# A change to a kernel

A Trainium2 kernel in raw Bass. Each change is traced through the code before it is run; then its result is given, and at the end why.

## The inputs

From the reference program:

~~~python
kernel_name = 'mk_macaron_d2_jaxref_r8_7617b0'
~~~

The reference program's inputs, by name, type and shape:

~~~text
L0_attn_x: float32 [4, 1024, 256]
L0_attn_wq: float32 [256, 256]
L0_attn_wk: float32 [256, 256]
L0_attn_wv: float32 [256, 256]
L0_attn_wo: float32 [256, 256]
L0_ffn_wq_gate: int32 [704, 256]
L0_ffn_s_gate: float32 [704]
L0_ffn_wq_up: int32 [704, 256]
L0_ffn_s_up: float32 [704]
L0_ffn_wq_down: int32 [256, 704]
L0_ffn_s_down: float32 [256]
L1_attn_W_qkv: float32 [256, 768]
L1_attn_W_o: float32 [256, 256]
L1_ffn_w_norm: float32 [256]
L1_ffn_w_router: float32 [256, 32]
L1_ffn_w_gate: float32 [32, 256, 176]
L1_ffn_w_up: float32 [32, 256, 176]
L1_ffn_w_down: float32 [32, 176, 256]
L1_ffn_sw_gate: float32 [256, 704]
L1_ffn_sw_up: float32 [256, 704]
L1_ffn_sw_down: float32 [704, 256]
L1_ffn_w_shared_gate: float32 [256, 1]
~~~

## The kernel

This version passes the check below. Parts that the changes do not touch are left out, as marked.

~~~python
from contextlib import ExitStack
import concourse.bass as bass
from concourse import mybir
import numpy as np
F32 = mybir.dt.float32
BF16 = mybir.dt.bfloat16
F16 = mybir.dt.float16
I32 = mybir.dt.int32
U32 = mybir.dt.uint32
ALU = mybir.AluOpType
ACT = mybir.ActivationFunctionType
AX = mybir.AxisListType
P = 128
B, T, D = 4, 1024, 256
# ... lines 15 to 18 left out
NH, HD = 16, 16
# ... lines 20 to 32 left out
VW = 32
ROPE = HD // 2
LIFT = 1024.0
START = 1
CONST = {}
_at = 0
for _name, _w in (("ident", P), ("tri", P), ("mask_qk", P), ("mask_kq", P), ("expert", NE), ("token", NT),
                  ("slopes", NH * 6), ("kbase", TPB * 3), ("kpos", 3), ("rope", TPB * 2 * ROPE), ("slot", NE)):
# ... lines 41 to 45 left out
def constants():
# ... lines 47 to 58 left out
    slopes = (2.0 ** (-8.0 / np.arange(1, NH + 1, dtype=np.float32))).astype(np.float32)
# ... lines 60 to 67 left out
    inv = (1.0 / 10000.0 ** (np.arange(0, HD, 2, dtype=np.float32) / np.float32(HD))).astype(np.float32)
# ... lines 69 to 113 left out
def prepare_phase(core):
    nc, dram = core.nc, core.dram
    with ExitStack() as ctx:
# ... lines 117 to 129 left out
        c_in, q_in, s_in, w_in, x_in = sem("p_c_in"), sem("p_q_in"), sem("p_s_in", 0), sem("p_w_in"), sem("p_x_in")
        deq, turned, kept, stat = sem("p_deq"), sem("p_turned"), sem("p_kept"), sem("p_stat")
# ... lines 132 to 150 left out
        with nc.Block() as block:
            @block.sync
            def _(sp):
# ... lines 154 to 159 left out
                for w, name in enumerate(("L0_attn_wq", "L0_attn_wk", "L0_attn_wv", "L0_attn_wo")):
                    sp.dma_start(wn[:, w], dram[name].rearrange("(m p) d -> p m d", p=P)).then_inc(w_in, 16)
# ... lines 162 to 172 left out
            def _(act):
# ... lines 174 to 176 left out
                for n in range(1, len(jobs) // 4, 2):
                    act.wait_ge(turned, START + n + 1)
# ... lines 179 to 183 left out
            def _(dve):
# ... lines 185 to 201 left out
                for n in range(0, len(jobs) // 4, 2):
                    dve.wait_ge(turned, START + n + 1)
# ... lines 204 to 215 left out
            def _(pe):
                pe.wait_ge(c_in, START + 16)
                for n in range(len(jobs) // 4):
                    if 4 * n < nq:
                        pe.wait_ge(deq, START + 2 * FB + KC)
                    else:
                        pe.wait_ge(w_in, START + 16 * 4)
# ... lines 223 to 228 left out
                    last.then_inc(turned, 1)
def ffn0_phase(core, tag):
    nc = core.nc
    with ExitStack() as ctx:
# ... lines 233 to 249 left out
        root, scales = sem(tag + "root"), sem(tag + "scales")
        normed, turned, xh_ready, xT_ready = (sem(tag + n) for n in ("normed", "turned", "xh_ready", "xT_ready"))
# ... lines 252 to 255 left out
        with nc.Block() as block:
            @block.tensor
            def _(pe):
                def turn(c):
                    for i in range(CT):
                        pe.wait_ge(normed, START + c * CT + i + 1)
# ... lines 262 to 267 left out
                        last.then_inc(turned, 1)
# ... lines 269 to 305 left out
            def _(act):
                nc.scalar.activation(core.rstd[:], core.mv[:, :, 1], ACT.Sqrt, bias=core.eps[:, 0:1]).then_inc(root, 1)
                def keep_xT(c, s):
                    for b in range(2):
                        act.wait_ge(turned, START + c * CT + 2 * b + 2)
# ... lines 311 to 328 left out
            def _(dve):
                dve.wait_ge(root, START + 1)
                nc.vector.reciprocal(core.rstd[:], core.rstd[:]).then_inc(scales, 1)
                dve.wait_ge(scales, START + 1)
                nc.vector.tensor_scalar(core.rstd[:], core.rstd[:], LIFT, None, ALU.mult).then_inc(scales, 1)
                dve.wait_ge(scales, START + 2)
                def means(c):
                    dve.wait_ge(normed, START + c * CT)
# ... lines 337 to 342 left out
                def normalise(c, i):
                    t = c * CT + i
                    if not (isinstance(c, int) and c == 0):
                        dve.wait_ge(turned, START + (c - 1) * CT + i + 1)
                    dve.wait_ge(meaned, START + (c + 1) * 3)
                    nc.vector.tensor_scalar(xn[:, i, :], at(core.x, t), mean[:, i:i + 1],
                                            col(core.rstd, t), ALU.subtract, ALU.mult).then_inc(normed, 1)
# ... lines 350 to 364 left out
                def residual(c, ahead):
                    seen = 0
                    for i in range(CT):
# ... lines 368 to 376 left out
                        dve.wait_ge(scales, START + 1)
# ... lines 378 to 407 left out
def mixture_dense_phase(core, tag, acc, load):
    nc, dram = core.nc, core.dram
    NR = NE + 1
    with ExitStack() as ctx:
# ... lines 412 to 420 left out
        both = sb(tag + "both", [P, NT])
# ... lines 422 to 427 left out
        ones = sb(tag + "ones", [P, P], BF16)
# ... lines 429 to 440 left out
        before_ = sb(tag + "before", [P, CT + 1, NE], BF16)
# ... lines 442 to 451 left out
        names = ("w_in root1 root2 scales setup tables normed xn_sent turned xT_ready logit_s gu silu_s h_s down_s x_done "
                 "acc_sent shifted exp_s route masked ranked dest_ready placed lg_kept ranks_used gated posted")
        (w_in, root1, root2, scales, setup, tables, normed, xn_sent, turned, xT_ready, logit_s, gu_ready, silu_ready,
# ... lines 455 to 459 left out
        with nc.Block() as block:
            @block.sync
            def _(sp):
                full = (FB - 1) * P
                if load:
                    sp.dma_start(core.wgT[:], dram["L1_ffn_sw_gate"].rearrange("(k p) f -> p k f", p=P)).then_inc(w_in, 16)
                    sp.dma_start(core.wuT[:], dram["L1_ffn_sw_up"].rearrange("(k p) f -> p k f", p=P)).then_inc(w_in, 16)
                    sp.dma_start(core.wdT[:, 0:FB - 1, :], dram["L1_ffn_sw_down"][0:full].rearrange("(j p) d -> p j d", p=P)).then_inc(w_in, 16)
                    sp.dma_start(core.wdT[0:hid(FB - 1), FB - 1, :], dram["L1_ffn_sw_down"][full:FF]).then_inc(w_in, 16)
                sp.dma_start(wr[:, :, 0:NE], dram["L1_ffn_w_router"].rearrange("(k p) e -> p k e", p=P)).then_inc(w_in, 16)
                sp.dma_start(wr[:, :, NE:NR], dram["L1_ffn_w_shared_gate"].rearrange("(k p) e -> p k e", p=P)).then_inc(w_in, 16)
                sp.dma_start(wn[:].rearrange("p (k a) -> p k a", a=1),
                             dram["L1_ffn_w_norm"].rearrange("(k p a) -> p k a", p=P, a=1)).then_inc(w_in, 16)
# ... lines 473 to 476 left out
                def send_xn(c):
                    sp.wait_ge(normed, START + (c + 1) * CT)
# ... lines 479 to 504 left out
            def _(pe):
                def turn(c):
                    for i in range(CT):
                        pe.wait_ge(normed, START + c * CT + i + 1)
# ... lines 509 to 513 left out
                        last.then_inc(turned, 1)
# ... lines 515 to 524 left out
                def rank(c):
                    pe.wait_ge(masked, START + c + 1)
                    for i in range(CT):
                        nc.tensor.matmul(ranks[:, i, :], tri[:], mask[:, i, :], start=True, stop=False)
                        last = nc.tensor.matmul(ranks[:, i, :], ones[:], before_[:, i, :], start=False, stop=True)
# ... lines 530 to 559 left out
                pe.wait_ge(w_in, START + 16 * (7 if load else 3))
# ... lines 561 to 568 left out
            def _(act):
                nc.scalar.activation(core.rstd[:], core.mv[:, :, 1], ACT.Sqrt, bias=core.eps[:, 0:1]).then_inc(root1, 1)
                act.wait_ge(scales, START + 3)
                nc.scalar.activation(both[:], tmp[:], ACT.Sqrt, bias=core.eps[:, 1:2]).then_inc(root2, 1)
                act.wait_ge(w_in, START + 16 * (7 if load else 3))
                def keep_xT(c, s):
                    for b in range(2):
                        act.wait_ge(turned, START + c * CT + 2 * b + 2)
# ... lines 577 to 603 left out
            def _(dve):
# ... lines 605 to 608 left out
                nc.vector.memset(ones[:], 1.0)
                nc.vector.tensor_copy(tri[:], core.const("tri")).then_inc(setup, 1)
                steps = 0
                def scale_step(instruction):
                    nonlocal steps
                    steps += 1
                    instruction.then_inc(scales, 1)
                    dve.wait_ge(scales, START + steps)
# ... lines 617 to 626 left out
                def normalise(c, i):
                    t = c * CT + i
                    if not (isinstance(c, int) and c == 0):
                        dve.wait_ge(turned, START + (c - 1) * CT + i + 1)
                        dve.wait_ge(xn_sent, START + c * 16)
                    nc.vector.tensor_scalar(xn[:, i, :], at(core.x, t), at(core.mv, t)[:, 0:1],
                                            col(both, t), ALU.subtract, ALU.mult).then_inc(normed, 1)
# ... lines 634 to 730 left out
def experts_phase(core, tag, acc):
    nc, dram = core.nc, core.dram
    with ExitStack() as ctx:
# ... lines 734 to 752 left out
        names = "small_in gidx_s turned xgT_s gu_s silu_s h_s h_turned hT_s dn_s y_s added posted"
        (small_in, gidx_s, turned, xgT_s, gu_s, silu_s, h_s, h_turned, hT_s, dn_s, y_s,
# ... lines 755 to 769 left out
        with nc.Block() as block:
# ... lines 771 to 811 left out
            def _(pe):
                def turn(it, e, s):
# ... lines 814 to 816 left out
                    last.then_inc(turned, 1)
# ... lines 818 to 852 left out
            def _(act):
                act.wait_ge(small_in, START + 32)
                def keep(e, s):
                    act.wait_ge(turned, START + e + 1)
# ... lines 857 to 910 left out
            @block.sync
            def _(sp):
                for b in range(B):
                    sp.dma_start(core.x[:, b * TPB:(b + 1) * TPB, :],
                                 acc[b * T:(b + 1) * T, :].rearrange("(i p) d -> p i d", p=P)).then_inc(back[b], 16)
            @block.vector
            def _(dve):
                for t in range(NT):
                    if t % TPB == 0:
                        dve.wait_ge(back[t // TPB], START + 16)
                    last = nc.vector.bn_stats(bn[:, t, :], core.x[:, t, :])
                last.then_inc(stats, 1)
                dve.wait_ge(stats, START + 1)
                for t in range(NT):
                    nc.vector.bn_aggr(core.mv[:, t, :], bn[:, t, :])
def spread(ap, axis, n):
    u = ap.unsqueeze(axis)
    shape = list(u.shape)
    shape[axis] = n
    return u.to_broadcast(shape)
def attention_phase(core, tag, second):
    nc, dram = core.nc, core.dram
    W = 6 * HD + (6 if second else 0)
    WM = W + 3
    GH = 4
    NG = NH // GH
    HALF = 512
    QH = T // HALF
    KPH = HALF // P
    units = [(h, kt, max(0, kt - KPH * h) * P if second else 0)
             for h in range(QH) for kt in range(KPH * (h + 1) if second else TPB)]
    U = len(units)
    chunks = [(j, qt, kh, min(HALF, (qt + 1) * P - kh * HALF) if second else HALF)
              for j in range(GH) for qt in range(TPB) for kh in range(2)
              if not second or (qt + 1) * P > kh * HALF]
    C = len(chunks)
    AHEAD = 3 * C // U
    TURN_AT = C + 3
    def beside(g, u):
        at = (g + 1) * C + AHEAD + C * u // U if g < NG - 1 else NG * C
        return min(at, NG * C)
    m_unit = next(u for u in range(U) if beside(0, u) >= 2 * C)
    assert all(beside(g, m_unit) == (g + 2) * C for g in range(NG - 1))
    firsts = sorted(chunks, key=lambda c: max(c[1], (c[2] * HALF + c[3] - 1) // P))
    BESIDE_OPS = (0, 1, 2, 1, 3, 1)
    EARLY = sum(BESIDE_OPS)
    EARLIER = (TPB // 2 - 1) * EARLY + sum(BESIDE_OPS[:4])
    for i in range(TPB // 2, TPB):
        for placed, tiles in (((i - TPB // 2) * EARLY + sum(BESIDE_OPS[:4]), i), ((i - TPB // 2 + 1) * EARLY, i + 1)):
            assert i == TPB - 1 and tiles > i or all(max(c[1], (c[2] * HALF + c[3] - 1) // P) < tiles for c in firsts[:placed])
    NV = 2
    SB = 3
    y_unit = 2 + next(u for u in range(U) if units[u][0])
    Y_LATE = 2
    assert Y_LATE < y_unit != m_unit + 1
    with ExitStack() as ctx:
        sb, ps, sem = scope(core, ctx)
        xn = sb(tag + "xn", [P, TPB, D])
        y = xn
        xT = sb(tag + "xT", [P, KC, T])
        qk = sb(tag + "qk", [P, 2, 2 * NH, HD])
        rot = sb(tag + "rot", [P, 2, 2 * NH, ROPE])
        rest = sb(tag + "rest", [P, 2, NH, HD])
        A = sb(tag + "A", [P, 2, 2, NH, W], BF16)
        QT = sb(tag + "QT", [WM, NH, T], BF16)
        KT = sb(tag + "KT", [WM, NH, T], BF16)
        V = sb(tag + "V", [P, TPB, NH, HD])
        Vg = sb(tag + "Vg", [P, TPB, GH, VW])
        E = sb(tag + "E", [P, 2, GH, HALF])
        Ysb = sb(tag + "Ysb", [P, 2, HALF])
        rden = sb(tag + "rden", [P, KPH, GH])
        mx = sb(tag + "mx", [P, GH, TPB, 2])
        m = sb(tag + "m", [P, GH, TPB])
        mrest = sb(tag + "mrest", [P, GH, TPB])
        mparts = sb(tag + "mparts", [P, GH, 3, TPB], BF16)
        mT = sb(tag + "mT", [GH * 3 * TPB, P], BF16)
        yT = sb(tag + "yT", [P, 2, KC, P])
        bn8 = sb(tag + "bn8", [P, TPB, 6])
        carrier = sb(tag + "carrier", [P, 1])
        mv8 = sb(tag + "mv8", [P, TPB, 2])
# ... lines 991 to 1001 stand in the diff
        def tile_bank(i):
            return bank[:, (i // 2) % 2, :].rearrange("p (k h c) -> p k h c", k=KC, h=2)
        def ops_bank(n):
            return bank[:, 5 + n % 2, :].bitcast(BF16).rearrange("p (h c) -> p h c", h=8)
        def slot(q):
            return bank[:, (0, 1, 7)[q % SB] if q < C else 5 + q % SB, :]
        def early(i, n):
            at = (i - TPB // 2) * EARLY + sum(BESIDE_OPS[:n])
            return (at, at + BESIDE_OPS[n]) if i >= TPB // 2 else (0, 0)
        def before(b, per_batch, n):
            return b * per_batch + max(n, 0)
        nc.all_engine_barrier()
        with nc.Block() as block:
            @block.sync
            def _(sp):
                if second:
                    sp.dma_start(core.wqkvT[:], dram["L1_attn_W_qkv"].rearrange("(k p) e -> p k e", p=P)).then_inc(w_in, 16)
                    sp.dma_start(core.woT[:], dram["L1_attn_W_o"].rearrange("(k p) e -> p k e", p=P)).then_inc(w_in, 16)
                def rows(b, g):
                    sp.wait_ge(mT_kept, START + b * NG + g + 1)
                    for j in range(GH):
                        h = g * GH + j
                        dst = QT[W:WM, h, :].rearrange("r (q c) -> r q c", c=P)
                        sp.dma_start(dst, mT[j * 3 * TPB:(j + 1) * 3 * TPB, :]).then_inc(m_rows, 16)
                with sp.Fori(0, B) as b:
                    for g in range(NG):
                        rows(b, g)
            @block.gpsimd
            def _(pool):
                def rope(b, i):
                    tab = core.const("rope").rearrange("p (i s r) -> p i s r", i=TPB, s=2)
                    z = qk[:, i % 2]
                    pool.wait_ge(qk_kept, START + b * TPB + i + 1)
                    pool.wait_ge(roped, START + b * 2 * TPB + 2 * i)
                    H2 = ROPE // 2
                    nc.gpsimd.tensor_tensor(rot[:, 1, :, 0:H2], z[:, :, H2:ROPE], spread(tab[:, i, 1, 0:H2], 1, 2 * NH), ALU.mult)
                    nc.gpsimd.tensor_tensor(rot[:, 1, :, H2:ROPE], z[:, :, 0:H2], spread(tab[:, i, 1, H2:ROPE], 1, 2 * NH), ALU.mult)
                    nc.gpsimd.tensor_tensor(rot[:, 0, :, :], z[:, :, 0:ROPE], spread(tab[:, i, 0, :], 1, 2 * NH),
                                            ALU.mult).then_inc(roped, 1)
                    pool.wait_ge(roped, START + b * 2 * TPB + 2 * i + 1)
                    nc.gpsimd.tensor_tensor(z[:, :, 0:ROPE], rot[:, 0], rot[:, 1], ALU.add).then_inc(roped, 1)
                def rests(b, i):
                    pool.wait_ge(part1, START + b * TPB + i + 1)
                    pool.wait_ge(parts, START + b * TPB + i)
                    for q, slot in ((0, 0), (1, 1)):
                        a = A[:, i % 2, q, :, 0:6 * HD].rearrange("p h (s d) -> p h s d", d=HD)
                        nc.gpsimd.tensor_tensor(rest[:, q], qk[:, i % 2, q * NH:(q + 1) * NH, :], a[:, :, slot, :],
                                                ALU.subtract).then_inc(rested, 1)
                def third_parts(b, i):
                    pool.wait_ge(part2, START + b * TPB + i + 1)
                    for q, low, slot in ((0, 3, 5), (1, 0, 2)):
# ... lines 1053 to 1058 stand in the diff
                    for i in range(TPB):
                        if not second and i + 1 < TPB:
                            rope(b, i + 1)
# ... lines 1062 to 1068 stand in the diff
                        one = Vg[:, :, :, HD:HD + 1].to_broadcast([P, TPB, GH, HD])
                        nc.gpsimd.tensor_tensor(Vg[:, :, :, 0:HD], own, one, ALU.mult).then_inc(v_group, 1)
            @block.tensor
            def _(pe):
                def max_chunks(b, lo, hi, used=None):
                    for n in range(lo, hi):
                        head, (j, qt, kh, w) = n // C * GH, (chunks if n >= C else firsts)[n % C]
                        pe.wait_ge(reduced, START + b * NG * C + max(n - SB + 1, 0))
                        if n == lo and used is not None:
                            pe.wait_ge(used[0], START + used[1])
                        out = slot(n)[:, 0:w]
                        q = QT[0:W, head + j, qt * P:(qt + 1) * P]
                        k = KT[0:W, head + j, kh * HALF:kh * HALF + w]
                        diag = second and qt * P < kh * HALF + w <= (qt + 1) * P
                        last = nc.tensor.matmul(out, q, k, start=True, stop=not diag)
                        if diag:
                            last = nc.tensor.matmul(out[:, w - P:w], ident_b[:], masks[:, 0, :], start=False, stop=True)
                        last.then_inc(chunk_done, 1)
                def turn_max(b, G, n):
                    pe.wait_ge(m_step, START + (G + 1) * 4)
                    pe.wait_ge(reduced, START + b * NG * C + n - SB + 1)
                    out = slot(n)[0:GH * 3 * TPB].bitcast(BF16)[:, 0:P]
                    nc.tensor.transpose(out, mparts[:].rearrange("p j r q -> p (j r q)"), ident_b[:]).then_inc(m_turned, 1)
                def score_pair(G, g, u, pair):
                    (half, kt, c0), head = units[u], g * GH
                    pe.wait_ge(exps, START + G * 2 * U + (2 * u - 1 + pair if u or g else 0))
                    for j in (2 * pair, 2 * pair + 1):
                        out = bank[:, j, c0:HALF]
                        k = KT[:, head + j, kt * P:(kt + 1) * P]
                        q = QT[:, head + j, half * HALF + c0:(half + 1) * HALF]
                        diag = second and kt >= KPH * half
                        last = nc.tensor.matmul(out, k, q, start=True, stop=not diag)
                        if diag:
                            last = nc.tensor.matmul(out[:, 0:P], ident_b[:], masks[:, 1, :], start=False, stop=True)
                    last.then_inc(scored, 1)
                def pv_unit(G, u):
                    half, kt, c0 = units[u]
                    first, final = u == 0 or units[u - 1][0] != half, u == U - 1 or units[u + 1][0] != half
                    pe.wait_ge(exps, START + G * 2 * U + 2 * u + 2)
                    if first:
                        pe.wait_ge(y_kept, START + G * NV + half)
                    if u == 0:
                        pe.wait_ge(v_group, START + G + 1)
                    for j in range(GH):
                        last = nc.tensor.matmul(bank[VW * j:VW * (j + 1), 4, c0:HALF], Vg[:, kt, j, :], E[:, u % 2, j, c0:HALF],
                                                start=first, stop=final, tile_position=(0, VW * j))
                    last.then_inc(pv, 1)
                def turn_y(b, G, half, n):
                    pe.wait_ge(reduced, START + b * NG * C + n - SB + 1)
                    pe.wait_ge(y_kept, START + G * NV + half + 1)
                    pe.wait_ge(y_normed, START + G * NV + half)
                    for i in range(KPH):
                        last = nc.tensor.transpose(slot(n)[:, i * P:(i + 1) * P], Ysb[:, half, i * P:(i + 1) * P], ident)
                    last.then_inc(y_turned, 1)
                def group(b, g, more):
                    G = b * NG + g
                    pe.wait_ge(m_rows, START + (G + 1) * GH * 16)
                    for u in range(U):
                        lo, hi = beside(g, u), beside(g, u + 1)
                        used = None
                        if u == Y_LATE and g:
                            turn_y(b, G - 1, 1, lo)
                            used = (y_normed, G * NV)
                        if u == y_unit:
                            turn_y(b, G, 0, lo)
                            used = (y_normed, G * NV + 1)
                        if u == m_unit + 1 and more:
                            turn_max(b, G + 1, lo)
                            used = (mT_kept, G + 2)
                        a, z = min(lo + 1, hi), min(lo + 2, hi)
                        score_pair(G, g, u, 0)
                        max_chunks(b, lo, a, used)
                        score_pair(G, g, u, 1)
                        max_chunks(b, a, z)
                        if u:
                            pv_unit(G, u - 1)
                        elif g:
                            pv_unit(G - 1, U - 1)
                        max_chunks(b, z, hi)
                    if not more:
                        pv_unit(G, U - 1)
                        turn_y(b, G, 1, beside(g, U))
                def turn_tile(b, i):
                    pe.wait_ge(normed, START + b * TPB + i + 1)
                    if i >= 4:
                        pe.wait_ge(xT_kept, START + b * (TPB // 2) + i // 2 - 1)
                    for k in range(KC):
                        last = nc.tensor.transpose(tile_bank(i)[:, k, i % 2, :], xn[:, i, k * P:(k + 1) * P], ident)
                    last.then_inc(turned, 1)
                def project(b, i):
                    if i < TPB:
                        pe.wait_ge(xT_kept, START + b * (TPB // 2) + i // 2 + 1)
                        pe.wait_ge(qk_kept, START + before(b, TPB, i - 1))
                        for k in range(KC):
                            nc.tensor.matmul(bank[:, 2 + i % 2, :], xT[:, k, i * P:(i + 1) * P], core.wqkvT[:, k, 0:2 * D],
                                             start=(k == 0), stop=(k == KC - 1))
                    max_chunks(b, *early(i - 3, 4))
                    if i < TPB:
                        pe.wait_ge(v_kept, START + before(b, TPB, i))
                        for k in range(KC):
                            last = nc.tensor.matmul(bank[:, 4, 0:D], xT[:, k, i * P:(i + 1) * P], core.wqkvT[:, k, 2 * D:3 * D],
                                                    start=(k == 0), stop=(k == KC - 1))
                        last.then_inc(qkv, 1)
                    max_chunks(b, *early(i - 3, 5))
                def turn_ops(b, i):
                    pe.wait_ge(parts, START + b * TPB + i + 1)
                    for n in range(4):
                        pe.wait_ge(ops_dve, START + b * 3 * TPB + 3 * i + max(n - 1, 0))
                        if n == 1:
                            pe.wait_ge(ops_act, START + b * TPB + i)
                        for h in range(8):
                            last = nc.tensor.transpose(ops_bank(n)[0:W, h, :], A[:, i % 2, n // 2, (n % 2) * 8 + h, :], ident_b[:])
                        last.then_inc(ops_turned, 1)
                        max_chunks(b, *early(i, n))
                def turn_out(b, i):
                    pe.wait_ge(yT_kept, START + before(b, TPB, i - 1))
                    for k in range(KC):
                        last = nc.tensor.transpose(bank[:, i % 2, k * P:(k + 1) * P], y[:, i, k * P:(k + 1) * P], ident)
                    last.then_inc(out_turned, 1)
                def out_proj(b, i):
                    pe.wait_ge(yT_kept, START + b * TPB + i + 1)
                    pe.wait_ge(x_done, START + before(b, TPB, i - 1))
                    for k in range(KC):
# ... lines 1192 to 1199 stand in the diff
                        turn_tile(b, i)
                    project(b, 0)
                    project(b, 1)
                    for i in range(4, TPB):
                        turn_tile(b, i)
                    for i in range(TPB):
                        project(b, i + 2)
# ... lines 1207 to 1212 stand in the diff
                    for g in range(NG):
                        group(b, g, g + 1 < NG)
                    pe.wait_ge(y_normed, START + (b + 1) * NG * NV)
                    turn_out(b, 0)
                    for i in range(TPB):
                        if i + 1 < TPB:
                            turn_out(b, i + 1)
                        out_proj(b, i)
            @block.scalar
            def _(act):
                nc.scalar.activation(core.rstd[:], core.mv[:, :, 1], ACT.Sqrt, bias=core.eps[:, 0:1]).then_inc(root, 1)
                def take(b, i):
                    act.wait_ge(qkv, START + b * TPB + i + 1)
                    act.wait_ge(rested, START + before(b, 2 * TPB, 2 * (i - 1)))
                    nc.scalar.activation(V[:, i, :, :], bank[:, 4, 0:D].rearrange("p (h d) -> p h d", d=HD),
                                         ACT.Copy).then_inc(v_kept, 1)
                    pq = bank[:, 2 + i % 2, :].rearrange("p (h d) -> p h d", d=HD)
                    nc.scalar.activation(qk[:, i % 2, 0:NH, :], pq[:, 0:NH], ACT.Copy, scale=HD ** -0.5)
                    nc.scalar.activation(qk[:, i % 2, NH:2 * NH, :], pq[:, NH:2 * NH], ACT.Copy).then_inc(qk_kept, 1)
                def first_parts(b, i):
                    act.wait_ge(qk_kept if second else roped, START + b * TPB * (1 if second else 2) + (i + 1) * (1 if second else 2))
                    act.wait_ge(ops_turned, START + before(b, 4 * TPB, 4 * (i - 1)))
                    for q, slots in ((0, slice(0, 3)), (1, slice(1, 6, 2))):
                        dst = A[:, i % 2, q, :, 0:6 * HD].rearrange("p h (s d) -> p h s d", d=HD)[:, :, slots, :]
# ... lines 1237 to 1242 stand in the diff
                    half, kt, c0 = units[u]
                    act.wait_ge(pv, START + G * U + (u - 1 if u or g else 0))
                    for pair in range(2):
                        act.wait_ge(scored, START + G * 2 * U + 2 * u + pair + 1)
                        nc.scalar.activation(E[:, u % 2, 2 * pair:2 * pair + 2, c0:HALF], bank[:, 2 * pair:2 * pair + 2, c0:HALF],
                                             ACT.Exp).then_inc(exps, 1)
                def keep_y(G, half):
                    done = sum(1 for h, _, _ in units if h <= half)
                    act.wait_ge(pv, START + G * U + done)
                    act.wait_ge(y_turned, START + G * NV + half)
                    nc.scalar.activation(Ysb[:, half, :], bank[:, 4, :], ACT.Copy).then_inc(y_kept, 1)
                def group(b, g):
                    for u in range(U):
                        exp_unit(b * NG + g, g, u)
                        if u == 0 and g:
                            keep_y(b * NG + g - 1, 1)
                        if u and units[u][0] != units[u - 1][0]:
                            keep_y(b * NG + g, 0)
                    if g == NG - 1:
                        keep_y(b * NG + g, 1)
                with act.Fori(0, B) as b:
                    def keep_tiles(k):
                        act.wait_ge(turned, START + b * TPB + 2 * k + 2)
                        dst = xT[:, :, 2 * k * P:2 * (k + 1) * P].rearrange("p k (h c) -> p k h c", h=2)
                        nc.scalar.activation(dst, tile_bank(2 * k), ACT.Copy).then_inc(xT_kept, 1)
                    keep_tiles(0)
                    keep_tiles(1)
                    take(b, 0)
                    keep_tiles(2)
                    keep_tiles(3)
                    for i in range(TPB + 1):
                        if i + 1 < TPB:
                            take(b, i + 1)
                        if i < TPB:
                            first_parts(b, i)
                        if i:
                            keep_ops(b, i - 1)
                    for g in range(NG):
                        group(b, g)
                    for i in range(TPB):
                        act.wait_ge(out_turned, START + b * TPB + i + 1)
                        act.wait_ge(out_done, START + before(b, TPB, i - 1))
                        nc.scalar.activation(yT[:, i % 2], bank[:, i % 2, 0:D].rearrange("p (k c) -> p k c", k=KC),
                                             ACT.Copy).then_inc(yT_kept, 1)
            @block.vector
# ... lines 1288 to 1297 stand in the diff
                    nc.vector.tensor_copy(masks[:, 1, :], core.const("mask_kq")).then_inc(consts_b, 1)
                    for s in range(2):
                        nc.vector.tensor_copy(A[:, s, 0, :, 6 * HD:W], core.const("slopes").rearrange("p (h s) -> p h s", h=NH))
                        last = nc.vector.tensor_copy(A[:, s, 1, :, 6 * HD + 3:W], spread(core.const("kpos"), 1, NH))
                    last.then_inc(consts_b, 1)
                dve.wait_ge(scales, START + 1)
                def second_parts(b, i):
                    if second:
                        nc.vector.tensor_copy(A[:, i % 2, 1, :, 6 * HD:6 * HD + 3],
                                              spread(core.const("kbase")[:, 3 * i:3 * i + 3], 1, NH))
                    for q, slots in ((0, slice(3, 5)), (1, slice(0, 5, 4))):
                        dve.wait_ge(rested, START + b * 2 * TPB + 2 * i + q + 1)
                        dst = A[:, i % 2, q, :, 0:6 * HD].rearrange("p h (s d) -> p h s d", d=HD)[:, :, slots, :]
                        last = nc.vector.tensor_copy(dst, spread(rest[:, q], 2, 2))
                    last.then_inc(part2, 1)
                def keep_ops(b, i):
                    for n in range(3):
                        dve.wait_ge(ops_turned, START + b * 4 * TPB + 4 * i + n + 1)
                        dst = (QT if n // 2 == 0 else KT)[0:W, (n % 2) * 8:(n % 2) * 8 + 8, i * P:(i + 1) * P]
                        nc.vector.tensor_copy(dst, ops_bank(n)[0:W]).then_inc(ops_dve, 1)
                        if n:
                            reduce_chunks(b, *early(i, n))
                    reduce_chunks(b, *early(i, 3))
                def reduce_chunks(b, lo, hi):
                    for n in range(lo, hi):
                        j, qt, kh, w = (chunks if n >= C else firsts)[n % C]
                        dve.wait_ge(chunk_done, START + b * NG * C + n + 1)
                        nc.vector.tensor_reduce(mx[:, j, qt, kh:kh + 1], slot(n)[:, 0:w], AX.X, ALU.max).then_inc(reduced, 1)
                def maxima(G):
                    dve.wait_ge(reduced, START + (G + 1) * C)
                    nc.vector.tensor_reduce(m[:], mx[:], AX.X, ALU.max).then_inc(m_step, 1)
                    dve.wait_ge(m_step, START + G * 4 + 1)
                    nc.vector.tensor_scalar(mparts[:, :, 0, :], m[:], -1.0, None, ALU.mult).then_inc(m_step, 1)
                    dve.wait_ge(m_step, START + G * 4 + 2)
                    nc.vector.scalar_tensor_tensor(out=mrest[:], in0=m[:], scalar=-1.0, in1=mparts[:, :, 0, :],
# ... lines 1333 to 1339 stand in the diff
                    dve.wait_ge(m_rows, START + G * GH * 16)
                    nc.vector.tensor_copy(mT[:], slot(n)[0:GH * 3 * TPB].bitcast(BF16)[:, 0:P]).then_inc(mT_kept, 1)
                def norm_y(G, g, half, n):
                    z = slot(n).rearrange("p (i j v) -> p i j v", i=KPH, j=GH)
                    dve.wait_ge(y_turned, START + G * NV + half + 1)
                    dve.wait_ge(y_normed, START + G * NV + half)
                    nc.vector.reciprocal(rden[:], z[:, :, :, HD]).then_inc(y_step, 1)
                    dve.wait_ge(y_step, START + G * NV + half + 1)
                    dst = y[:, half * KPH:(half + 1) * KPH, bass.ds(g * GH * HD, GH * HD)].rearrange("p i (j d) -> p i j d", d=HD)
                    nc.vector.tensor_tensor(dst, z[:, :, :, 0:HD], spread(rden[:], 3, HD), ALU.mult).then_inc(y_normed, 1)
                def group(b, g, more):
                    G = b * NG + g
                    for u in range(U):
                        if u == Y_LATE and g:
                            norm_y(G - 1, g - 1, 1, beside(g, u))
                        if u == y_unit:
                            norm_y(G, g, 0, beside(g, u))
                        if u == m_unit and more:
                            maxima(G + 1)
                        if u == m_unit + 1 and more:
                            keep_max(G + 1, beside(g, u))
                        reduce_chunks(b, beside(g, u), beside(g, u + 1))
                    if not more:
                        norm_y(G, g, 1, beside(g, U))
                with dve.Fori(0, B) as b:
                    for i in range(TPB):
                        t = b * TPB + i
                        dve.wait_ge(out_turned, START + b * TPB)
                        nc.vector.tensor_scalar(xn[:, i, :], at(core.x, t), at(core.mv, t)[:, 0:1], col(core.rstd, t),
                                                ALU.subtract, ALU.mult).then_inc(normed, 1)
                    for i in range(TPB + 1):
                        if i:
                            keep_ops(b, i - 1)
                        if i < TPB:
                            second_parts(b, i)
                            for n in (4, 5):
                                reduce_chunks(b, *early(i - 1, n))
                    reduce_chunks(b, EARLIER, C)
                    maxima(b * NG)
                    reduce_chunks(b, C, TURN_AT)
                    keep_max(b * NG, TURN_AT)
                    reduce_chunks(b, TURN_AT, C + AHEAD)
                    for g in range(NG):
                        group(b, g, g + 1 < NG)
                    for i in range(TPB):
                        t = b * TPB + i
                        dve.wait_ge(out_done, START + t + 1)
                        nc.vector.tensor_tensor(at(core.x, t), bank[:, 2 + i % 2, 0:D], at(core.x, t), ALU.add).then_inc(x_done, 1)
                        dve.wait_ge(scales, START + 1)
                        dve.wait_ge(x_done, START + t + 1)
                        nc.vector.bn_stats(bn8[:, i, :], at(core.x, t)).then_inc(stats, 1)
                    dve.wait_ge(stats, START + (b + 1) * TPB)
                    nc.vector.memset(carrier[:], 0.0)
                    for i in range(TPB):
                        last = nc.vector.bn_aggr(mv8[:, i, :], bn8[:, i, :])
                    last.then_inc(aggregated, 1)
                    dve.wait_ge(aggregated, START + b + 1)
                    nc.vector.tensor_copy(core.mv[:, bass.ds(b * TPB, TPB), :], mv8[:])
def at(tensor, t):
    return tensor[:, t] if isinstance(t, int) else tensor[:, bass.ds(t, 1)].rearrange("p a d -> p (a d)")
def col(tensor, t):
    return tensor[:, t:t + 1] if isinstance(t, int) else tensor[:, bass.ds(t, 1)]
OUT_SHAPE = (NTOK + TRASH, D)
def store_phase(core):
    nc = core.nc
    with ExitStack() as ctx:
        _, _, sem = scope(core, ctx)
        stored = sem("stored")
        nc.all_engine_barrier()
        with nc.Block() as block:
            @block.sync
            def _(sp):
                sp.dma_start(core.dram["out"][0:NTOK, :].rearrange("(t p) d -> p t d", p=P), core.x[:]).then_inc(stored, 16)
                sp.wait_ge(stored, START + 16)
PHASES = ("prep", "ffn0", "attn0", "ffn0", "moe1", "attn1", "moe2")
def program(nc, dram, phases=PHASES):
    nc.disable_value_cache = True
    with ExitStack() as ctx:
        ctx.enter_context(nc.allow_non_contiguous_dma(reason="per-channel scales, once"))
        core = Core(nc, ctx, dram)
# ... lines 1420 to 1457 left out
~~~

## The check

Each version is built for the chip and then run in the instruction-level simulator with its race detector on. The run must end, and the outputs must be finite and agree with the reference within bounds. A version can fail by a data race, a semaphore race, a deadlock, NaN or inf, wrong values, a read of memory that it has not written, or a refusal by the build. The simulator fills memory that was never written with NaN and refuses most reads of bytes that still belong to an earlier tile. The race detector takes semaphore waits and drains, with what follows from them, as order. Queue order serves between TensorE's matmuls and transposes, except in the row-tile case below; on another engine it does not order a compute instruction's write after an earlier compute instruction's read, whatever the distance. It also counts as data races, when nothing orders them, two engines on one PSUM bank and 32-partition quadrant, reads included; two matmuls from different row tiles of one tiling mode into one bank and quadrant; and two Pool instructions in which different Q7 cores both read or both write the same 16 partitions, the cores being counted from each operand's start partition. A wait on an engine's compute instruction covers its earlier compute instructions. Most reads of SBUF or PSUM bytes last written under another tensor's name are refused, padding included.

## Change 1, to the kernel above

~~~diff
--- before.py
+++ after.py
@@ -991,11 +991,11 @@
         masks = sb(tag + "masks", [P, 2, P], BF16)
         bank = ps(tag + "bank", [P, 8, 512])
         ident, ident_b = core.const("ident"), core.ident_b
-        names = ("w_in ones consts_b root scales normed turned xT_kept qkv qk_kept v_kept roped part1 rested "
+        names = ("w_in pool_ones ones consts_b root scales normed turned xT_kept qkv qk_kept v_kept roped part1 rested "
                  "part2 parts ops_turned ops_dve ops_act chunk_done reduced v_group m_step m_turned mT_kept m_rows "
                  "scored exps pv y_kept y_turned y_step y_normed out_turned yT_kept out_done x_done stats aggregated")
         S = {n: sem(tag + n) for n in names.split()}
-        (w_in, ones, consts_b, root, scales, normed, turned, xT_kept, qkv, qk_kept, v_kept, roped, part1, rested,
+        (w_in, pool_ones, ones, consts_b, root, scales, normed, turned, xT_kept, qkv, qk_kept, v_kept, roped, part1, rested,
          part2, parts, ops_turned, ops_dve, ops_act, chunk_done, reduced, v_group, m_step, m_turned, mT_kept, m_rows,
          scored, exps, pv, y_kept, y_turned, y_step, y_normed, out_turned, yT_kept, out_done, x_done,
          stats, aggregated) = (S[n] for n in names.split())
@@ -1053,6 +1053,11 @@
                         a = A[:, i % 2, q, :, 0:6 * HD].rearrange("p h (s d) -> p h s d", d=HD)
                         last = nc.gpsimd.tensor_tensor(a[:, :, slot, :], rest[:, q], a[:, :, low, :], ALU.subtract)
                     last.then_inc(parts, 1)
+                nc.gpsimd.memset(KT[96:WM, NH // 2:NH, :], 1.0).then_inc(pool_ones, 1)
+                pool.wait_ge(pool_ones, START + 1)
+                nc.gpsimd.memset(Vg[:], 0.0).then_inc(pool_ones, 1)
+                pool.wait_ge(pool_ones, START + 2)
+                nc.gpsimd.memset(Vg[:, :, :, HD:HD + 1], 1.0).then_inc(pool_ones, 1)
                 with pool.Fori(0, B) as b:
                     if not second:
                         rope(b, 0)
@@ -1062,7 +1067,7 @@
                         rests(b, i)
                         third_parts(b, i)
                     for g in range(NG):
-                        pool.wait_ge(consts_b, START + 1)
+                        pool.wait_ge(pool_ones, START + 3)
                         pool.wait_ge(v_kept, START + (b + 1) * TPB)
                         pool.wait_ge(pv, START + (b * NG + g) * U)
                         own = V[:, :, g * GH:(g + 1) * GH, :]
@@ -1192,8 +1197,8 @@
                         last = nc.tensor.matmul(bank[:, 2 + i % 2, 0:D], yT[:, i % 2, k, :], core.woT[:, k, :],
                                                 start=(k == 0), stop=(k == KC - 1))
                     last.then_inc(out_done, 1)
-                pe.wait_ge(consts_b, START + 3 if second else 1)
                 if second:
+                    pe.wait_ge(consts_b, START + 2)
                     pe.wait_ge(w_in, START + 32)
                 with pe.Fori(0, B) as b:
                     for i in range(4):
@@ -1207,6 +1212,7 @@
                         turn_ops(b, i)
                     pe.wait_ge(ops_dve, START + (b + 1) * 3 * TPB)
                     pe.wait_ge(ops_act, START + (b + 1) * TPB)
+                    pe.wait_ge(pool_ones, START + 1)
                     max_chunks(b, EARLIER, TURN_AT)
                     turn_max(b, b * NG, TURN_AT)
                     max_chunks(b, TURN_AT, C + AHEAD, (mT_kept, b * NG + 1))
@@ -1237,6 +1243,8 @@
                         last = nc.scalar.activation(dst, spread(qk[:, i % 2, q * NH:(q + 1) * NH, :], 2, 3), ACT.Copy)
                     last.then_inc(part1, 1)
                 def keep_ops(b, i):
+                    if i == 0:
+                        act.wait_ge(pool_ones, START + 1)
                     act.wait_ge(ops_turned, START + b * 4 * TPB + 4 * i + 4)
                     nc.scalar.activation(KT[0:W, 8:16, i * P:(i + 1) * P], ops_bank(3)[0:W], ACT.Copy).then_inc(ops_act, 1)
                 def exp_unit(G, g, u):
@@ -1288,10 +1296,7 @@
             def _(dve):
                 dve.wait_ge(root, START + 1)
                 nc.vector.reciprocal(core.rstd[:], core.rstd[:]).then_inc(scales, 1)
-                nc.vector.memset(KT[96:WM, :, :], 1.0).then_inc(ones, 1)
-                nc.vector.memset(Vg[:], 0.0).then_inc(ones, 1)
-                dve.wait_ge(ones, START + 2)
-                nc.vector.memset(Vg[:, :, :, HD:HD + 1], 1.0).then_inc(consts_b, 1)
+                nc.vector.memset(KT[96:WM, 0:NH // 2, :], 1.0).then_inc(ones, 1)
                 if second:
                     nc.vector.memset(mx[:], NEG)
                     nc.vector.tensor_copy(masks[:, 0, :], core.const("mask_qk"))
@@ -1333,7 +1338,7 @@
                                                    op0=ALU.mult, op1=ALU.subtract).then_inc(m_step, 1)
                     dve.wait_ge(m_step, START + G * 4 + 3)
                     nc.vector.tensor_copy(mparts[:, :, 1, :], mrest[:]).then_inc(ones, 1)
-                    dve.wait_ge(ones, START + 2 + G + 1)
+                    dve.wait_ge(ones, START + 1 + G + 1)
                     nc.vector.tensor_tensor(mparts[:, :, 2, :], mrest[:], mparts[:, :, 1, :], ALU.subtract).then_inc(m_step, 1)
                 def keep_max(G, n):
                     dve.wait_ge(m_turned, START + G + 1)
~~~

### Trace

1. The hunks in order.
- Names: one new semaphore, `pool_ones`, is added to both the string and the unpacking.
- Pool prologue: three memsets (KT rows 96:WM of heads 8..15, all of Vg, Vg column HD), each incrementing `pool_ones`, with waits for 1 and 2 between them.
- Pool group loop: the wait on `consts_b` becomes `pool_ones` START+3.
- PE prologue: `consts_b` is waited only if `second`, for START+2.
- PE before `max_chunks(b, EARLIER, TURN_AT)`: a new wait, `pool_ones` START+1.
- ACT `keep_ops`: the same wait when i == 0.
- DVE prologue: KT memset cut to heads 0..7; two Vg memsets and one wait removed.
- DVE `maxima`: the `ones` base drops from 2 to 1.

2. Names. `S` is keyed by name and unpacked through `names.split()`, so the new word takes the same place in both. First attention: W = 96, WM = 99. Second: W = 102, WM = 105. Rows 96:WM are 3 or 9 partitions starting at 96. The halves 0:8 and 8:16 together cover all 16 heads. No tensor is added, so space does not move.

3. Is each Pool memset legal? KT and Vg are SBUF tensors allocated with `sb`, and the Trainium skill's GPSIMD reference lists memset among that engine's operations; only PSUM is barred. Values 0.0 and 1.0 suit BF16 and F32. The partition pitch is untouched and the later dims stay inside one row. Nothing here is refused.

4. Do different Q7 cores write the same 16 partitions? The KT memset starts at partition 96, so by the check's counting core 0 writes 96..104. The Vg memset starts at 0, so core 6 writes 96..111. The GPSIMD reference says consecutive Pool instructions are no barrier between cores. Between them stands `pool.wait_ge(pool_ones, START + 1)`, which requires the KT memset's completion (1+1 = 2). The clash is ordered. The second and third memsets write the same Vg column, and `pool.wait_ge(pool_ones, START + 2)` orders that pair. Every later Pool operand starts at partition 0, hence has the same core mapping.

5. Vg before its first read. Pool reads `Vg[:, :, :, HD:HD + 1]` and writes columns 0:HD after waiting `pool_ones` START+3, thus after all three memsets. Columns 17..31 keep zeros. PE reads Vg in `pv_unit`, where u == 0 waits `v_group` START+G+1; that increment sits on the Pool multiply after the memsets, and waiting on it covers them. For G = 0 the value is START+1; for the last G = 15 it is START+16. Later overwrites of 0:HD keep the `pv` wait. After the change no reader of Vg depends on DVE for the memsets.

6. KT rows of heads 0..7, DVE half. In the first attention nothing rewrites rows 96:99; `score_pair` reads them. PE lost `consts_b` START+1 there. Does another wait cover the memset? `turn_tile(b, 0)` waits `normed` START+1, from a DVE instruction issued after the memset, and a wait on it covers earlier ones. PE is therefore ordered before any score. In the second attention `keep_ops` n = 2 writes `KT[0:W, 0:8]`, rows 96:102 overlapping the memset on the same engine. The removed `dve.wait_ge(ones, START + 2)` had covered this. A remaining path is: `second_parts(b, 0)` increments `part2` after the memset; Pool `third_parts` waits `part2` START+1 and increments `parts`; PE `turn_ops` waits `parts` START+1 and increments `ops_turned`; DVE waits that before the copy. The write-after-write is ordered by this chain.

7. KT rows of heads 8..15, Pool half. ACT writes `KT[0:W, 8:16]`, overlapping in rows 96:102 for `second`. At i = 0 of each trip it waits `pool_ones` START+1 first; i = 1..7 follow it in ACT order. PE's early chunks n < C use `head = n // C * GH` = 0, so heads 0..3, which are DVE's half. Chunks C..C+AHEAD use heads 4..7. Heads 8 and up are read only in groups, after `pe.wait_ge(pool_ones, START + 1)`, with `ops_act` START+(b+1)*8 beside it. Group g = 2 at b = 0 reads head 8 rows 0:WM with all bytes written; the same holds for g = 3.

8. Counting `ones`. DVE adds 1 for the KT memset, then 1 per `maxima`. At G = 0 the mparts copy brings the value to START+2, and the wait is START+1+0+1 = START+2. At G = 15 the value is START+17 and so is the wait. Could the memset's increment stand in for the copy's? The total needs both. No other `ones` waiter is printed.

9. Counting `consts_b`. The Vg increment is gone; in `second` masks give 1 and the slopes/kpos copies give 2. PE waits START+2, covering masks and both constant columns of A before `turn_ops`. In the first attention there is no increment and no wait left: the Pool wait moved to `pool_ones`. A stale wait there would hang, but the group loop shows `pool_ones`.

10. Counting `pool_ones`. Only Pool increments it, outside the Fori, to START+3, with each step waited before the next except the last. Waits for 1, 2 and 3 each have one meaning. In trips b = 1..3 they stay satisfied, no clear being printed. The Pool prologue waits for nothing from another engine, so PE and ACT cannot close a cycle with it.

11. Phase start. Pool now writes KT and Vg without DVE's earlier wait on `root`. Does an earlier phase's access survive? `nc.all_engine_barrier()` precedes the Block; ACT's Sqrt on `core.mv`, last written by DVE in the preceding phase, relies on the same barrier with no semaphore. How `sem` sets START is left out; the new name goes through it like the rest.

12. DVE neighbours. The KT memset follows the reciprocal on disjoint bytes; rstd readers still follow `dve.wait_ge(scales, START + 1)`. In `second`, mx, masks and A were already written after the removed wait without needing it: none touches KT or Vg.

13. Weighing. No place leads to a failure. The riskiest new access is the Pool memset starting at partition 96 beside the full-height Vg memset, closed by `pool.wait_ge(pool_ones, START + 1)`; next is DVE's unwaited overlap on KT rows 96:102, closed through `part2`, `parts` and `ops_turned`. The forecast is that the version passes.

Verdict before the run: it passes the check (chance of passing: 90 in 100).

### Result

The version passed the check.

## Why change 1 passed

A near version failed with a data race:

~~~text
RaceCondition: Serialization hazard (Pool instruction with Q7 core 0 writing SBUF partitions 96-111 then Pool instruction with Q7 core 6 writing SBUF partitions 96-111): the earlier instruction is Pool instruction #10 and engine Pool is only synchronized with Pool instructions through #9 when the current instruction issues; two Q7 cores both reading, or both writing, the same 16 SBUF partitions at the same time can corrupt data and hang the Pool engine (seen on trn2 hardware). Make the Pool engine wait for the earlier instruction's completion before it issues the current one.
Earlier instruction:
[cut]
~~~

From that version to this one:

~~~diff
--- before.py
+++ after.py
@@ -1055,4 +1055,5 @@
                     last.then_inc(parts, 1)
                 nc.gpsimd.memset(KT[96:WM, NH // 2:NH, :], 1.0).then_inc(pool_ones, 1)
+                pool.wait_ge(pool_ones, START + 1)
                 nc.gpsimd.memset(Vg[:], 0.0).then_inc(pool_ones, 1)
                 pool.wait_ge(pool_ones, START + 2)
~~~

The easiest place to break is the first pair of Pool memsets. `nc.gpsimd.memset(KT[96:WM, NH // 2:NH, :], 1.0)` starts at partition 96, so Q7 core 0 serves the block 96-111. `nc.gpsimd.memset(Vg[:], 0.0)` starts at partition 0, so core 6 serves that block. The two tensors share no bytes; the clash is between cores on the same 16 partitions.

The rule comes from the message: two cores both writing the same 16 partitions need the earlier instruction complete before the next issues. The Trainium skill's GPSIMD reference supports the need: consecutive Pool instructions are no barrier between cores.

`pool.wait_ge(pool_ones, START + 1)` supplies that completion. The near version differs only by lacking this line, and its message names core 0 then core 6 on 96-111, with Pool synchronized only through #9 while the earlier instruction is #10. The message names no operand, but #10 is likely the KT memset. The old kernel ran both memsets on DVE, where no Q7 cores take part.

The other moved work also holds. PE and ACT wait `pool_ones` for KT heads 8 to 15, and the Vg multiply waits START + 3. The `ones` base of 1 matches the single DVE memset that still increments it.

The trace in hindsight. Step 4 decided it: it named core 0 against core 6 and the wait between them, which the near version's message confirms. One sentence of step 6 is false: in the first attention PE did not lose a wait for START+1. The old line `pe.wait_ge(consts_b, START + 3 if second else 1)` parses as `(START + 3) if second else 1`, so it waited there for 1, which is START and not START+1. The conclusion of step 6 stands, since it rests on `normed`. Recounted: `ones` stands at START+2 for G = 0 and START+17 for G = 15; `pool_ones` ends at START+3; rows 96:WM are 3 or 9. The pass settles, for the simulator, the doubt in step 6 about DVE's overlap on KT rows 96:102, and the counts in steps 8 to 10. Step 11 rests partly on left-out lines: how `sem` sets START, and for the first attention which DVE lines last wrote `core.mv`. What the chip does with this version was not run.

To carry over. When memsets move from DVE to Pool, compare the start partitions of neighbouring Pool operands: where a block of 16 partitions falls to different Q7 cores that both write it, look for a wait on the earlier one's completion, even if the tensors are disjoint.
